# Hand-off of the expert hidden layer between the Tensor and Scalar engines in the attention phase, counted per PSUM bank

A Trainium2 kernel in raw Bass, reviewed for correctness before it was run.

## The reference

~~~python
import numpy as np
import jax
import jax.numpy as jnp
def _softmax(x, axis=-1):
    return jax.nn.softmax(x, axis=axis)
def _gelu(x):
    return jax.nn.gelu(x, approximate=True)
def _silu(x):
    return jax.nn.silu(x)
def _sigmoid(x):
    return jax.nn.sigmoid(x)
def _layernorm(x, axis=-1, eps=1e-05):
    m = jnp.mean(x, axis=axis, keepdims=True)
    v = jnp.var(x, axis=axis, keepdims=True)
    return (x - m) / jnp.sqrt(v + eps)
def _scatter_add(tgt, idx, src, axis=0):
    return tgt.at[idx].add(src)
def _segment_sum(src, seg, n):
    return jax.ops.segment_sum(src, seg, n)
kernel_name = 'mk_gnn_ffn_d2_gnn_r16_3b7cc6'
def setup_inputs(seed: int=0):
    np.random.seed(seed)
    _w = jnp.asarray
    def _rec_inputs():
        import jax
        import jax.numpy as jnp
        _gk = jax.random.key(seed)
        x = -0.0003713 + 1 * jax.random.normal(jax.random.fold_in(_gk, 1), (6250, 256), jnp.float32)
        src = jax.random.randint(jax.random.fold_in(_gk, 2), (100000,), 0, 6250, jnp.int32)
        dst = jax.random.randint(jax.random.fold_in(_gk, 3), (100000,), 0, 6250, jnp.int32)
        _o = jnp.argsort(dst, stable=True)
        src = src[_o]
        dst = dst[_o]
        edge_type_16 = jax.random.randint(jax.random.fold_in(_gk, 13), (100000,), 0, 16, jnp.int32)
        edge_weight1 = jax.random.uniform(jax.random.fold_in(_gk, 14), (100000, 1), jnp.float32, 0.0, 0.999998)
        return (x, src, dst, edge_type_16, edge_weight1)
    x, src, dst, edge_type_16, edge_weight1 = _rec_inputs()
    def _L0_gnn_setup():
        import jax, jax.numpy as jnp
        import numpy as np
        N_NODES = 3125
        N_EDGES = 100000
        H_SIZE = 256
        HEADS = 8
        HEAD_DIM = H_SIZE // HEADS
        NEG_SLOPE = 0.2
        key = jax.random.key(seed)
        k_x, k_e, k_w, k_as, k_ad, k_b = jax.random.split(key, 6)
        x = jax.random.normal(k_x, (N_NODES, H_SIZE), dtype=jnp.float32)
        edge_index = jax.random.randint(k_e, (2, N_EDGES), 0, N_NODES, dtype=jnp.int64)
        scale = 1.0 / np.sqrt(H_SIZE)
        W = jax.random.normal(k_w, (H_SIZE, HEADS, HEAD_DIM), dtype=jnp.float32) * scale
        att_src = jax.random.normal(k_as, (HEADS, HEAD_DIM), dtype=jnp.float32) * scale
        att_dst = jax.random.normal(k_ad, (HEADS, HEAD_DIM), dtype=jnp.float32) * scale
        bias = jnp.zeros((H_SIZE,), dtype=jnp.float32)
        return {'x': x, 'edge_index': edge_index, 'W': W, 'att_src': att_src, 'att_dst': att_dst, 'bias': bias}
    _L0_gnn_all = _L0_gnn_setup()
    _L0_gnn_in = {k: v for k, v in _L0_gnn_all.items() if k in ('W', 'att_src', 'att_dst', 'bias')}
    del _L0_gnn_all
    def _L0_ffn_setup():
        import jax, jax.numpy as jnp
        import numpy as np
        B, K, D = (512, 16, 256)
        E = 32
        H = int(D * 0.25)
        key = jax.random.key(seed)
        ks = jax.random.split(key, 7)
        d_rs = D ** (-0.5)
        h_rs = H ** (-0.5)
        x = jax.random.normal(ks[0], (B, K, D), dtype=jnp.float32)
        router_w = jax.random.uniform(ks[1], (E, D), jnp.float32, -d_rs, d_rs)
        router_b = jax.random.uniform(ks[2], (E,), jnp.float32, -d_rs, d_rs)
        W1 = jax.random.uniform(ks[3], (E, D, H), jnp.float32, -h_rs, h_rs)
        b1 = jax.random.uniform(ks[4], (E, H), jnp.float32, -h_rs, h_rs)
        W2 = jax.random.uniform(ks[5], (E, H, D), jnp.float32, -d_rs, d_rs)
        b2 = jax.random.uniform(ks[6], (E, D), jnp.float32, -d_rs, d_rs)
        return {'x': x, 'router_w': router_w, 'router_b': router_b, 'W1': W1, 'b1': b1, 'W2': W2, 'b2': b2}
    _L0_ffn_all = _L0_ffn_setup()
    _L0_ffn_in = {k: v for k, v in _L0_ffn_all.items() if k in ('router_w', 'router_b', 'W1', 'b1', 'W2', 'b2')}
    del _L0_ffn_all
    def _L1_gnn_setup():
        import jax, jax.numpy as jnp
        import numpy as np
        N_NODES = 1250
        N_EDGES = 20000
        NUM_RELS = 16
        IN_FEAT = 256
        OUT_FEAT = 256
        key = jax.random.key(seed)
        k_h, k_w, k_n, k_s, k_d, k_r = jax.random.split(key, 6)
        h = jax.random.normal(k_h, (N_NODES, IN_FEAT), dtype=jnp.float32)
        weight = jax.random.normal(k_w, (NUM_RELS, IN_FEAT, OUT_FEAT), dtype=jnp.float32)
        norm = jax.random.uniform(k_n, (N_EDGES, 1), dtype=jnp.float32)
        src = jax.random.randint(k_s, (N_EDGES,), 0, N_NODES, dtype=jnp.int32)
        dst = jax.random.randint(k_d, (N_EDGES,), 0, N_NODES, dtype=jnp.int32)
        rel_type = jax.random.randint(k_r, (N_EDGES,), 0, NUM_RELS, dtype=jnp.int32)
        return {'h': h, 'weight': weight, 'norm': norm, 'src': src, 'dst': dst, 'rel_type': rel_type}
    _L1_gnn_all = _L1_gnn_setup()
    _L1_gnn_in = {k: v for k, v in _L1_gnn_all.items() if k in ('weight',)}
    del _L1_gnn_all
    def _L1_ffn_setup():
        import math
        import jax, jax.numpy as jnp
        import numpy as np
        CAPACITY_FACTOR = 1.25
        TOP_K = 2
        LN_EPS = 1e-05
        def _layer_norm(x, gamma, beta):
            mu = jnp.mean(x, axis=-1, keepdims=True)
            var = jnp.var(x, axis=-1, keepdims=True)
            return (x - mu) * jax.lax.rsqrt(var + LN_EPS) * gamma + beta
        key = jax.random.key(seed)
        ks = jax.random.split(key, 4)
        B, S, D, F, E = (8, 256, 256, 512, 8)
        x = jax.random.normal(ks[0], (B, S, D), dtype=jnp.float32)
        Wr = jax.random.normal(ks[1], (D, E), dtype=jnp.float32) / np.sqrt(D)
        br = jnp.zeros((E,), jnp.float32)
        W1 = jax.random.normal(ks[2], (E, D, F), dtype=jnp.float32) / np.sqrt(D)
        b1 = jnp.zeros((E, F), jnp.float32)
        W2 = jax.random.normal(ks[3], (E, F, D), dtype=jnp.float32) / np.sqrt(F)
        b2 = jnp.zeros((E, D), jnp.float32)
        gamma = jnp.ones((D,), jnp.float32)
        beta = jnp.zeros((D,), jnp.float32)
        return {'x': x, 'Wr': Wr, 'br': br, 'W1': W1, 'b1': b1, 'W2': W2, 'b2': b2, 'gamma': gamma, 'beta': beta}
    _L1_ffn_all = _L1_ffn_setup()
    _L1_ffn_in = {k: v for k, v in _L1_ffn_all.items() if k in ('Wr', 'br', 'W1', 'b1', 'W2', 'b2', 'gamma', 'beta')}
    del _L1_ffn_all
    return {'x': x, 'src': src, 'dst': dst, 'edge_type_16': edge_type_16, 'edge_weight1': edge_weight1, 'L0_gnn_W': _L0_gnn_in['W'], 'L0_gnn_att_src': _L0_gnn_in['att_src'], 'L0_gnn_att_dst': _L0_gnn_in['att_dst'], 'L0_gnn_bias': _L0_gnn_in['bias'], 'L0_ffn_router_w': _L0_ffn_in['router_w'], 'L0_ffn_router_b': _L0_ffn_in['router_b'], 'L0_ffn_W1': _L0_ffn_in['W1'], 'L0_ffn_b1': _L0_ffn_in['b1'], 'L0_ffn_W2': _L0_ffn_in['W2'], 'L0_ffn_b2': _L0_ffn_in['b2'], 'L1_gnn_weight': _L1_gnn_in['weight'], 'L1_ffn_Wr': _L1_ffn_in['Wr'], 'L1_ffn_br': _L1_ffn_in['br'], 'L1_ffn_W1': _L1_ffn_in['W1'], 'L1_ffn_b1': _L1_ffn_in['b1'], 'L1_ffn_W2': _L1_ffn_in['W2'], 'L1_ffn_b2': _L1_ffn_in['b2'], 'L1_ffn_gamma': _L1_ffn_in['gamma'], 'L1_ffn_beta': _L1_ffn_in['beta']}
def reference(x, src, dst, edge_type_16, edge_weight1, L0_gnn_W, L0_gnn_att_src, L0_gnn_att_dst, L0_gnn_bias, L0_ffn_router_w, L0_ffn_router_b, L0_ffn_W1, L0_ffn_b1, L0_ffn_W2, L0_ffn_b2, L1_gnn_weight, L1_ffn_Wr, L1_ffn_br, L1_ffn_W1, L1_ffn_b1, L1_ffn_W2, L1_ffn_b2, L1_ffn_gamma, L1_ffn_beta):
    import jax
    import jax.numpy as jnp
    def _L0_gnn_ref(x, edge_index, W, att_src, att_dst, bias):
        import jax, jax.numpy as jnp
        import numpy as np
        N_NODES = 3125
        N_EDGES = 100000
        H_SIZE = 256
        HEADS = 8
        HEAD_DIM = H_SIZE // HEADS
        NEG_SLOPE = 0.2
        N = x.shape[0]
        h = jnp.einsum('nf,fhd->nhd', x, W)
        a_src = jnp.sum(h * att_src, axis=-1)
        a_dst = jnp.sum(h * att_dst, axis=-1)
        src = edge_index[0]
        dst = edge_index[1]
        e = jax.nn.leaky_relu(a_src[src] + a_dst[dst], NEG_SLOPE)
        e_max = jax.ops.segment_max(e, dst, num_segments=N)
        e_exp = jnp.exp(e - e_max[dst])
        denom = jax.ops.segment_sum(e_exp, dst, num_segments=N)
        alpha = e_exp / (denom[dst] + 1e-16)
        msg = h[src] * alpha[:, :, None]
        out = jax.ops.segment_sum(msg, dst, num_segments=N)
        out = out.reshape(N, -1) + bias
        return jax.nn.relu(out)
    def _L0_ffn_ref(x, router_w, router_b, W1, b1, W2, b2):
        import jax, jax.numpy as jnp
        import numpy as np
        B, K, D = (512, 16, 256)
        E = 32
        H = int(D * 0.25)
        xf = x.reshape(-1, D)
        logits = xf @ router_w.T + router_b
        idx = jnp.argmax(logits, axis=-1)
        w1t = jnp.take(W1, idx, axis=0)
        h = jnp.einsum('nd,ndh->nh', xf, w1t) + jnp.take(b1, idx, axis=0)
        h = jax.nn.relu(h)
        w2t = jnp.take(W2, idx, axis=0)
        out = jnp.einsum('nh,nhd->nd', h, w2t) + jnp.take(b2, idx, axis=0)
        out = jax.nn.relu(out)
        return out.reshape(x.shape)
    def _L1_gnn_ref(h, weight, norm, src, dst, rel_type):
        import jax, jax.numpy as jnp
        import numpy as np
        N_NODES = 1250
        N_EDGES = 20000
        NUM_RELS = 16
        IN_FEAT = 256
        OUT_FEAT = 256
        transformed = jnp.einsum('ni,rio->rno', h, weight)
        msg = transformed[rel_type, src] * norm
        out = jax.ops.segment_sum(msg, dst, num_segments=h.shape[0])
        return out
    def _L1_ffn_ref(x, Wr, br, W1, b1, W2, b2, gamma, beta):
        import math
        import jax, jax.numpy as jnp
        import numpy as np
        CAPACITY_FACTOR = 1.25
        TOP_K = 2
        LN_EPS = 1e-05
        def _layer_norm(x, gamma, beta):
            mu = jnp.mean(x, axis=-1, keepdims=True)
            var = jnp.var(x, axis=-1, keepdims=True)
            return (x - mu) * jax.lax.rsqrt(var + LN_EPS) * gamma + beta
        B, S, D = x.shape
        E = Wr.shape[1]
        N = B * S
        K = TOP_K
        logits = jnp.mean(x, axis=1) @ Wr + br
        routing_weights = jax.nn.softmax(logits, axis=-1)
        capacity = float(math.ceil(N * CAPACITY_FACTOR / E))
        expected_loads = routing_weights.sum(axis=0) * (N / B)
        scale = jnp.where(expected_loads > capacity, capacity / expected_loads, 1.0)
        routing_weights = jax.nn.softmax(routing_weights * scale, axis=-1)
        rw_tok = jnp.broadcast_to(routing_weights[:, None, :], (B, S, E)).reshape(N, E)
        top_w, top_i = jax.lax.top_k(rw_tok, K)
        top_w = jax.nn.softmax(top_w, axis=-1)
        xf = x.reshape(N, D)
        h = jax.nn.gelu(jnp.einsum('nd,edf->enf', xf, W1) + b1[:, None, :], approximate=False)
        y = jnp.einsum('enf,efd->end', h, W2) + b2[:, None, :]
        w_dense = jnp.zeros((N, E), x.dtype).at[jnp.arange(N)[:, None], top_i].add(top_w)
        out = jnp.einsum('ne,end->nd', w_dense, y).reshape(B, S, D)
        out = _layer_norm(out + x, gamma, beta)
        return out
    edge_index = jnp.stack([src, dst])
    x = x + _L0_gnn_ref(_layernorm(x, axis=-1), edge_index, L0_gnn_W, L0_gnn_att_src, L0_gnn_att_dst, L0_gnn_bias)
    x = x + _L0_ffn_ref(_layernorm(x, axis=-1)[None], L0_ffn_router_w, L0_ffn_router_b, L0_ffn_W1, L0_ffn_b1, L0_ffn_W2, L0_ffn_b2)[0]
    x = x + _L1_gnn_ref(_layernorm(x, axis=-1), L1_gnn_weight, edge_weight1, src, dst, edge_type_16)
    x = x + _L1_ffn_ref(_layernorm(x, axis=-1)[None], L1_ffn_Wr, L1_ffn_br, L1_ffn_W1, L1_ffn_b1, L1_ffn_W2, L1_ffn_b2, L1_ffn_gamma, L1_ffn_beta)[0]
    return x
_drawn_inputs = setup_inputs
def setup_inputs(seed=0):
    import zlib
    import numpy as np
    out = dict(_drawn_inputs(seed))
    spreads = {'L0_gnn_bias': (0.0, 0.1),
     'L1_ffn_br': (0.0, 0.493),
     'L1_ffn_b1': (0.0, 2.0),
     'L1_ffn_b2': (0.0, 2.0),
     'L1_ffn_gamma': (1.0, 0.6),
     'L1_ffn_beta': (0.0, 2.0)}
    factors = {'L0_ffn_b1': 5.785, 'L1_ffn_Wr': 4.835, 'L1_ffn_W1': 5.496, 'L1_ffn_W2': 4.943}
    for name, (base, spread) in spreads.items():
        noise = np.random.default_rng([zlib.crc32(name.encode()), seed]).standard_normal(out[name].shape)
        drawn = base * np.exp(spread * noise) if base else spread * noise
        out[name] = jnp.asarray(drawn.astype(out[name].dtype))
    for name, factor in factors.items():
        out[name] = (out[name] * factor).astype(out[name].dtype)
    return out
~~~

## The kernel before

This version failed with a data race:

~~~text
PsumBankConflict: PSUM bank conflict (core 0): Activation READ(bank2) and the earlier PE WRITE(bank2) both use PSUM bank 2, partitions 0-31, and nothing orders them: the earlier instruction is PE instruction #239 and engine Activation is only synchronized with PE instructions through #237. Two engines may not access one 2048-byte PSUM bank within the same 32-partition quadrant at the same time, reads included and whether or not their bytes overlap (here partitions 0-127 on PE and 0-127 on Activation): the bank is one single-ported RAM per partition and the hardware does not arbitrate. On trn2 the NEFF runs to completion and NRT reports TRAINIUM_NC_ERROR_TYPE_PSUM_COLLISION (NRT_EXEC_COMPLETED_WITH_ERR, code 1004), a colliding read can return corrupted data and a colliding Activation or DVE write is mostly dropped; measured for every pairing of a PE write, an Activation read or write and a DVE read or write in one block, clean across quadrants and across banks. Order the two with a semaphore wait, or put them on different banks. (neuron-cc's scheduler fences such pairs, in a pass concourse does not run; Tile serializes the accesses to each PSUM bank.)
Prior Instruction I-3137 :  PE Matmult out=[dt.float32@bank2_set+256:[[512, 128], [1, 256]]] in=[dt.float32@mo_xt_set+256:[[512, 128], [1, 256]], dt.float32@mo_w1_set+2176:[[4096, 128], [1, 128]]] start_tensor_calc=False stop_tensor_calc=False tile_size=(128, 128) tile_position=(0, 0) 
[cut]
~~~

Parts that the change does not touch are left out, as marked.

~~~python
from contextlib import ExitStack, contextmanager
import concourse.bass as bass
import concourse.mybir as mybir
F32 = mybir.dt.float32
BF16 = mybir.dt.bfloat16
I32 = mybir.dt.int32
U32 = mybir.dt.uint32
ALU = mybir.AluOpType
ACT = mybir.ActivationFunctionType
AX = mybir.AxisListType.X
P = 128
N_NODES, N_EDGES, D = 6250, 100000, 256
NT = -(-N_NODES // P)
NP = NT * P
HEADS, HEAD_DIM = 8, 32
HW = HEAD_DIM + 1
HROW = HEADS * HW
RELS = 16
KD = D // P
EPS = 1e-5
C_ADST, C_START, C_DEG, C_ID, REC = D, D + HEADS, D + HEADS + 1, D + HEADS + 2, D + HEADS + 4
CHUNKS = -(-N_EDGES // P)
CG = -(-CHUNKS // P)
STRIP = CHUNKS
EP = P * STRIP
WIN = 32
SLICE = 23
SLICES = STRIP // SLICE
JCOL = 4
COLS = [2 * JCOL] + [JCOL] * (WIN // JCOL - 2)
SLOTS = len(COLS)
AT = [sum(COLS[:s]) for s in range(SLOTS)]
# ... lines 33 to 35 left out
LAST = SLOTS - 1
assert sum(COLS) == sum(COLS1) == WIN and COLS[LAST] == JCOL
DBINS = 64
E0, H0 = 32, 64
E1, H1 = 8, 512
CAPACITY = float(-(-N_NODES * 5 // (4 * E1)))
NEVER = -3e38
LOWEST = -1e38
U = 7
assert U * U == NT and SLICES * SLICE == STRIP
class Chain:
    def __init__(self, p, eng, sem):
# ... lines 48 to 50 left out
    def total(self):
        return self.base + self.n
    def __call__(self, ins, alone=False):
        ins.then_inc(self.sem, 1)
        self.n += 1
# ... lines 56 to 60 left out
class Program:
    def __init__(self, nc, ctx, a):
        self.nc, self.ctx, self.a = nc, ctx, a
        self.in_use = []
        self.bank = [ctx.enter_context(nc.psum_tensor(f"bank{i}", [P, 512], F32)) for i in range(8)]
# ... lines 66 to 84 left out
        self.h_table = nc.dram_tensor("h_table", (NP, HROW), F32, kind="Internal").ap()
        self.windows = nc.dram_tensor("windows", (EP, 2 * WIN), F32, kind="Internal").ap()
        self.records = nc.dram_tensor("records", (NP, REC), F32, kind="Internal").ap()
        self.transformed = nc.dram_tensor("transformed", (NP * RELS, D), F32, kind="Internal").ap()
    def alone(self, eng):
        eng.sem_inc(self.passed, 1)
    def keep(self, name, shape, dt):
        return self.ctx.enter_context(self.nc.sbuf_tensor(name, shape, dt))
    def sem(self, name):
        self.in_use.append(self.nc.alloc_semaphore(name))
# ... lines 95 to 111 left out
class Front:
    LAG = 2
    def __init__(self, p, ctx, name):
        nc = p.nc
        self.p = p
        self.xn = [ctx.enter_context(nc.sbuf_tensor(f"{name}_xn{u}", [P, D], F32)) for u in range(U)]
        self.xt = [ctx.enter_context(nc.sbuf_tensor(f"{name}_xt{u}", [P, D], F32)) for u in range(U)]
        self.stats = ctx.enter_context(nc.sbuf_tensor(f"{name}_stats", [P, NT, 6], F32))
        self.varied, self.rooted, self.normed, self.turned, self.copied = (
            p.sem(f"{name}_{x}") for x in ("varied", "rooted", "normed", "turned", "copied"))
    def moments(self, dve, chain, row=None):
# ... lines 123 to 126 left out
        chain(dve.reciprocal(ms[:, :, 3], ms[:, :, 2]))
    def root(self, act, known=False):
        ms = self.p.ms
        if not known:
            act.wait_ge(self.varied, 1)
        act.activation(ms[:, :, 2], ms[:, :, 1], ACT.Sqrt, bias=self.p.eps[:, 0:1]).then_inc(self.rooted, 1)
    def norm(self, dve, x, g, u):
        ms = self.p.ms
# ... lines 135 to 149 left out
    def start(self, eng, *sems):
        for s in sems:
            eng.sem_inc(s, U)
    def scalar_loop(self, act, used, store=None):
        self.root(act)
        self.start(act, self.copied)
        with act.Fori(0, U) as i:
            for u in range(U if store is None else U + self.LAG):
                if u < U:
                    self.copy(act, i * U + u, u, used)
                if store is not None and u >= self.LAG:
                    store(i * U + (u - self.LAG), u - self.LAG)
def done(g):
# ... lines 163 to 182 left out
def search_and_project(p: Program):
    nc, a = p.nc, p.a
    with p.phase() as ctx:
        def sb(n, s, d):
            return ctx.enter_context(nc.sbuf_tensor(n, s, d))
# ... lines 188 to 194 left out
        BY_VECTOR = 24
# ... lines 196 to 234 left out
        EARLY, BY_POOL = 14, 24
# ... lines 236 to 265 left out
        def _(pool):
# ... lines 267 to 288 left out
            pool.wait_ge(key_ready, 1)
            def slices(lo, hi):
                for q in range(lo, hi):
                    if q >= 2:
                        pool.wait_ge(wide_out[q % 2], 16 * (q // 2))
# ... lines 294 to 309 left out
        def _(dve):
# ... lines 311 to 320 left out
            for h in range(2):
                lo, hi = h * 4, min(4 * h + 4, CG)
                dve.wait_ge(piv_done, hi)
                chain(dve.tensor_copy(pivots[:, lo * P:hi * P], p.bank[h][:, 0:(hi - lo) * P]))
            chain(dve.tensor_scalar(edge_of[:], p.node[:, BY_VECTOR:], -0.5, None, ALU.add))
            dve.sem_inc(pivots_ready, 1)
            before = chain.total()
            with dve.Fori(0, BY_VECTOR) as t:
# ... lines 329 to 374 left out
            dve.tensor_tensor(hot[:], spread(bin_[:], 2, [P, NT, DBINS]), spread(p.count[:], 1, [P, NT, DBINS]),
                              ALU.is_equal).then_inc(hot_ready, 1)
            for lo, hi in halves:
                for g in range(lo, hi):
                    dve.wait_ge(counts_done, g + 1)
                    for n, to in enumerate((within, total)):
                        dve.tensor_copy(to[:, g * U:(g + 1) * U, :].rearrange("q t b -> q (t b)"),
                                        p.bank[2 * (g - lo) + n][:, 0:U * DBINS]).then_inc(counts_out, 1)
            dve.wait_ge(counts_out, 2 * U)
            rank_steps(dve, chain, hot[:], within, total, cum, base, within, rank[:], DBINS)
            dve.tensor_copy(rank_i[:], rank[:]).then_inc(rank_ready, 1)
        @block.tensor
        def _(pe):
# ... lines 388 to 410 left out
            pe.wait_ge(start_ready, 1)
            pe.matmul(p.bank[0][:, 0:NT], shift[:, 0, :], start[:, 0:NT], start=True, stop=False)
            pe.matmul(p.bank[0][:, 0:NT], shift[:, 1, :], start[:, 1:NT + 1], start=False, stop=True).then_inc(next_done, 1)
            pe.wait_ge(hot_ready, 1)
            for lo, hi in halves:
                if lo:
                    pe.wait_ge(counts_out, 2 * lo)
                for g in range(lo, hi):
                    rows = hot[:, g * U:(g + 1) * U, :].rearrange("q t b -> q (t b)")
                    pe.matmul(p.bank[2 * (g - lo)][:, 0:U * DBINS], p.earlier[:], rows, start=True, stop=True)
                    pe.matmul(p.bank[2 * (g - lo) + 1][:, 0:U * DBINS], p.onesb[:], rows, start=True, stop=True)\
                      .then_inc(counts_done, 1)
        @block.scalar
        def _(act):
            act.wait_ge(p.ready, 1)
            act.wait_ge(pivots_ready, 1)
            for t in range(NT + 1 - BY_VECTOR):
                if t >= 1:
                    act.wait_ge(signs_done, t)
                act.activation(sign_out[:], pivots[:], ACT.Sign, scale=-1.0, bias=edge_of[:, t:t + 1],
                               accum_out=signs[:, t:t + 1]).then_inc(signs_done, 1)
            rows = p.h_table.rearrange("(t q) c -> t q c", q=P)
            for u in range(U):
                act.sem_inc(h_stored[u], 16)
            def store(g, u):
                act.wait_ge(h_ready, done(g))
                act.dma_start(rows[bass.ds(g, 1)].rearrange("o q c -> (o q) c"), hrow[u][:]).then_inc(h_stored[u], 16)
            front.scalar_loop(act, h_psum, store)
            for q in range(BY_POOL, SLICES):
                act.wait_ge(wide_ready, q)
                act.wait_ge(wide_out[q % 2], 16 * (q // 2))
                for n in range(2):
                    ins = act.activation(wide[q % 2][:, :, n * WIN:(n + 1) * WIN], windows_of(q, n), ACT.Copy)
                ins.then_inc(wide_ready, 1)
def load_windows(p, pool, landed):
    for t in range(NT):
        pool.indirect_dma_start(out=p.win[:, t, :], out_offset=None, in_=p.windows[:],
                                in_offset=bass.IndirectOffsetOnAxis(ap=p.start_i[:, t:t + 1], axis=0)).then_inc(landed, 16)
def in_order(eng, n, item, last=None, slots=SLOTS, s=0):
    item(s)
    if s + 1 < slots:
        with eng.If(n > s + 1):
            in_order(eng, n, item, last, slots, s + 1)
        if last is not None:
            with eng.Else():
                last(s)
    elif last is not None:
        last(s)
def tile_row(p, g, lo=0, hi=D):
    return p.rec[:, bass.ds(g, 1), lo:hi].rearrange("q o d -> q (o d)")
def attention(p: Program):
    nc, a = p.nc, p.a
    PAIRS, SHARED = NT // 2, WIN // 2
    WIDTH = 2 * WIN - SHARED
    BLOCKS = E0 * H0 // P
    PT = 2 * P
    BIG = 2.0 ** 100
    with p.phase() as ctx:
        def sb(n, s, d):
            return ctx.enter_context(nc.sbuf_tensor(n, s, d))
        most = sb("most", [NT, 1], F32)
        most_i = sb("most_i", [1, NT], I32)
        row = sb("row", [1, 3, NT], F32)
        until_i = sb("until_i", [1, NT], I32)
        bias = sb("gat_bias", [P, D], F32)
        key = sb("gat_key", [P, WIN], I32)
        idx = [sb(f"gat_idx{u}", [P, WIN], I32) for u in range(2)]
        rows = sb("gat_rows", [P, WIDTH, HROW], F32)
        score = sb("gat_score", [P, 1 + WIN, HEADS], F32)
        place = sb("gat_place", [P, 2, WIN], F32)
        mask = sb("gat_mask", [P, WIN], F32)
        top = sb("gat_top", [P, 2, HEADS], F32)
        acc = sb("gat_acc", [P, HROW], F32)
        inv = sb("gat_inv", [P, 2, HEADS], F32)
        o = sb("gat_o", [P, D], F32)
        t_pos = sb("t_pos", [P, 3], F32)
        t_at_i = sb("t_at_i", [P, 1], I32)
        t_win = sb("t_win", [P, 2 * WIN], F32)
        t_key = sb("t_key", [P, JCOL], I32)
        t_idx_i = sb("t_idx_i", [P, JCOL], I32)
        t_mask = sb("t_mask", [P, JCOL], F32)
        t_buf = sb("t_buf", [P, JCOL, HROW], F32)
        t_score = sb("t_score", [P, JCOL * HEADS + HEADS], F32)
        t_max = sb("t_max", [P, HEADS], F32)
        t_fade = sb("t_fade", [P, HEADS], F32)
        t_acc = sb("t_acc", [P, HROW], F32)
        w1 = sb("mo_w1", [P, KD, E0 * H0], F32)
        w2 = sb("mo_w2", [P, BLOCKS, D], F32)
        b1_rows = sb("mo_b1_rows", [BLOCKS, P], F32)
        b1 = sb("mo_b1", [P, BLOCKS], F32)
        b2 = sb("mo_b2", [E0, D], F32)
        rw = sb("mo_rw", [E0, D], F32)
        rwt = sb("mo_rwt", [P, KD, E0], F32)
        rb = sb("mo_rb", [P, E0], F32)
        other = sb("mo_other", [E0, E0, H0], BF16)
        identb = sb("mo_identb", [P, P], BF16)
        stats = sb("mo_stats", [P, 2, 6], F32)
        mom = sb("mo_mom", [P, 2, 4], F32)
# ... lines 509 to 511 left out
        xn = sb("mo_xn", [P, 2, D], F32)
        xt = sb("mo_xt", [P, KD, PT], F32)
        logits = sb("mo_logits", [P, 2, E0], F32)
        best = sb("mo_best", [P, 2, 8], F32)
        best_i = sb("mo_best_i", [P, 2, 8], U32)
        expert = sb("mo_expert", [P, 2], F32)
        hot = sb("mo_hot", [P, 2, E0], BF16)
        nots = sb("mo_nots", [E0, PT], BF16)
        ones = sb("mo_ones", [E0, PT], F32)
        ht = sb("mo_ht", [P, BLOCKS, PT], F32)
        bias_in, start_ready, wins_in = (p.sem(x) for x in ("gat_bias_in", "gat_start_ready", "gat_wins_in"))
        turned, most_ready, row_done, tables = (p.sem(x) for x in ("deg_turned", "most_ready", "row_done", "tables"))
# ... lines 524 to 529 left out
        w_in, set_turned, set_ready, other_ready = (p.sem(f"mo_{x}") for x in ("w_in", "set_turned", "set_ready", "other_ready"))
        varied, rooted, warmed, normed, x_turned, copied, routed, chosen, one_turned, hot_ready, hidden, relued, made, taken = (
            p.sem(f"mo_{x}") for x in ("varied", "rooted", "warmed", "normed", "x_turned", "copied", "routed", "chosen",
                                       "one_turned", "hot_ready", "hidden", "relued", "made", "taken"))
        choosing, norming, ending = (p.sem(f"mo_{x}") for x in ("choosing", "norming", "ending"))
        block = ctx.enter_context(nc.Block())
# ... lines 536 to 541 left out
        def column(u, j):
            return WIDTH - 1 - j if u else j
        def columns(u, lo, hi):
            return rows[:, WIDTH - hi:WIDTH - lo, :] if u else rows[:, lo:hi, :]
        LAG = 3
        def in_pairs(eng, tile, ahead=0):
# ... lines 548 to 554 left out
        def _(sp):
            flat = a["L0_gnn_bias"]
            sp.dma_start(bias[:], bass.AP(tensor=flat.tensor, offset=0, ap=[[0, P], [1, D]])).then_inc(bias_in, 16)
            sp.dma_start(rw[:], a["L0_ffn_router_w"]).then_inc(w_in, 16)
            sp.dma_start(rb[:], bass.AP(tensor=a["L0_ffn_router_b"].tensor, offset=0, ap=[[0, P], [1, E0]])).then_inc(w_in, 16)
# ... lines 560 to 589 left out
                            .then_inc(gathered[u], 16)
                in_order(pool, n1, gather, slots=SLOTS1)
                with pool.If(n > SLOTS):
                    c0 = tail_base(pool, t)
                    with pool.Fori(SLOTS, n) as k:
                        c = c0 + k - SLOTS
                        pool.wait_ge(t_at, c + 1)
                        p.alone(pool)
                        pool.indirect_dma_start(out=t_win[:], out_offset=None, in_=p.windows[:],
                                                in_offset=bass.IndirectOffsetOnAxis(ap=t_at_i[:, 0:1], axis=0)).then_inc(t_window, 16)
                        pool.wait_ge(t_idx, c + 1)
                        p.alone(pool)
                        for j in range(JCOL):
                            pool.indirect_dma_start(out=t_buf[:, j, :], out_offset=None, in_=p.h_table[:],
                                                    in_offset=bass.IndirectOffsetOnAxis(ap=t_idx_i[:, j:j + 1], axis=0))\
                                .then_inc(t_rows, 16)
                        pool.wait_ge(t_done, c + 1)
                        p.alone(pool)
            pool.wait_ge(tables, 1)
            in_pairs(pool, tile)
            tile(PAIRS, 0, 2 * PAIRS)
        @block.scalar
        def _(act):
            act.wait_ge(tables, 1)
            def exps(i, u, t):
                n = items(act, t)
                act.wait_ge(scores_ready, t + 1)
                p.alone(act)
                act.activation(columns(u, 0, WIN).rearrange("q j c -> q (j c)")[:, HEAD_DIM::HW],
                               score[:, 1:, :].rearrange("q j h -> q (j h)"), ACT.Exp).then_inc(p_ready, 1)
                with act.If(n > SLOTS):
                    c0 = tail_base(act, t)
                    with act.Fori(SLOTS, n) as k:
                        act.wait_ge(t_scores, c0 + k - SLOTS + 1)
                        act.activation(t_buf[:].rearrange("q j c -> q (j c)")[:, HEAD_DIM::HW], t_score[:, 0:JCOL * HEADS], ACT.Exp)
                        act.activation(t_fade[:], t_score[:, JCOL * HEADS:], ACT.Exp).then_inc(t_p, 1)
            def root(g, tiles):
                act.wait_ge(varied, g + 1)
                p.alone(act)
                act.activation(mom[:, 0:tiles, 2], mom[:, 0:tiles, 1], ACT.Sqrt, bias=p.eps[:, 0:1]).then_inc(rooted, 1)
                act.activation(warm[:], p.eps[:], ACT.Exp)
            def copy(g, tiles):
                act.wait_ge(hidden, g * BLOCKS + 1)
                act.wait_ge(x_turned, g + 2)
                p.alone(act)
                act.activation(xt[:, :, 0:tiles * P], p.bank[0][:].rearrange("q (k c) -> q k c", k=KD)[:, :, 0:tiles * P],
                               ACT.Copy).then_inc(copied, 1)
            def one_hot(g, tiles):
                act.wait_ge(made, 2 * g + 1)
                act.wait_ge(one_turned, g + 2)
                p.alone(act)
                act.activation(nots[:, 0:tiles * P], p.bank[1][0:E0, P:P + tiles * P], ACT.Copy, bias=-1.0)
                act.activation(ones[:, 0:tiles * P], p.bank[1][0:E0, P:P + tiles * P], ACT.Copy).then_inc(hot_ready, 1)
            def relus(g, tiles, lo, hi):
                for b in range(lo, hi):
                    act.wait_ge(hidden, g * BLOCKS + b + 2)
                    p.alone(act)
                    act.activation(ht[:, b, 0:tiles * P], p.bank[2 + b // 2 % 2][:, b % 2 * PT:b % 2 * PT + tiles * P], ACT.Relu,
                                   bias=b1[:, b:b + 1]).then_inc(relued, 1)
            act.wait_ge(set_ready, 1)
            def tile(i, u, t, past=LAG):
                exps(i, u, t)
                if u == 0:
                    if past >= 1:
                        root(i - 1, 2)
                    if past >= 2:
                        one_hot(i - 2, 2)
                        relus(i - 2, 2, 0, BLOCKS // 2)
                else:
                    if past >= 2:
                        relus(i - 2, 2, BLOCKS // 2, BLOCKS)
                    if past >= 1:
                        copy(i - 1, 2)
            in_pairs(act, tile, LAG)
            exps(PAIRS, 0, 2 * PAIRS)
            root(PAIRS - 1, 2)
            one_hot(PAIRS - 2, 2)
            relus(PAIRS - 2, 2, 0, BLOCKS)
            copy(PAIRS - 1, 2)
            root(PAIRS, 1)
            one_hot(PAIRS - 1, 2)
            relus(PAIRS - 1, 2, 0, BLOCKS)
            copy(PAIRS, 1)
            one_hot(PAIRS, 1)
            relus(PAIRS, 1, 0, BLOCKS)
        @block.tensor
        def _(pe):
            pe.transpose(p.bank[0][0:NT, 0:P], p.rec[:, :, C_DEG], p.ident[:]).then_inc(turned, 1)
            pe.wait_ge(most_ready, 1)
            pe.matmul(p.bank[1][0:1, 0:NT], most[:], p.ident[0:NT, 0:NT], start=True, stop=True).then_inc(row_done, 1)
            pe.wait_ge(w_in, 16 * 7)
            for k in range(KD):
                pe.transpose(p.bank[2][:, k * E0:(k + 1) * E0], rw[:, k * P:(k + 1) * P], p.ident[0:E0, 0:E0])
            pe.transpose(p.bank[3][:, 0:BLOCKS], b1_rows[:], p.ident[0:BLOCKS, 0:BLOCKS]).then_inc(set_turned, 1)
            pe.wait_ge(set_ready, 1)
            pe.wait_ge(other_ready, 1)
            pe.wait_ge(tables, 1)
            for s in (x_turned, routed, one_turned, hidden, made):
                pe.sem_inc(s, 1)
            def turn(g, tiles):
                pe.wait_ge(copied, g + 1)
                pe.wait_ge(normed, g + 2)
                for u in range(tiles):
                    for k in range(KD):
                        ins = pe.transpose(p.bank[0][:, k * PT + u * P:k * PT + (u + 1) * P], xn[:, u, k * P:(k + 1) * P], p.ident[:])
                ins.then_inc(x_turned, 1)
            def route(g, tiles):
                pe.wait_ge(chosen, g + 1)
                pe.wait_ge(copied, g + 2)
                for u in range(tiles):
                    for k in range(KD):
                        ins = pe.matmul(p.bank[1][:, u * E0:(u + 1) * E0], xt[:, k, u * P:(u + 1) * P], rwt[:, k, :],
                                        start=(k == 0), stop=(k == KD - 1))
                ins.then_inc(routed, 1)
            def one_turn(g, tiles):
                pe.wait_ge(hot_ready, g + 1)
                pe.wait_ge(chosen, g + 2)
                for u in range(tiles):
                    ins = pe.matmul(p.bank[1][0:E0, P + u * P:P + (u + 1) * P], hot[:, u, :], identb[:], start=True, stop=True)
                ins.then_inc(one_turned, 1)
            def into(g, tiles):
                pe.wait_ge(hot_ready, g + 2)
                for b in range(BLOCKS):
                    pe.wait_ge(relued, g * BLOCKS + b + 1)
                    to = p.bank[2 + b // 2 % 2][:, b % 2 * PT:b % 2 * PT + tiles * P]
                    for k in range(KD):
                        pe.matmul(to, w1[:, k, b * P:(b + 1) * P], xt[:, k, 0:tiles * P], start=(k == 0), stop=False)
                    pe.matmul(to, other[:].rearrange("o e h -> o (e h)")[:, b * P:(b + 1) * P], nots[:, 0:tiles * P],
                              start=False, stop=True).then_inc(hidden, 1)
            def outof(g, u):
                pe.wait_ge(taken, 2 * g + u + 1)
                for b in range(BLOCKS):
                    if u == 0:
                        pe.wait_ge(relued, g * BLOCKS + b + 5)
                    pe.matmul(p.bank[4 + u][:, 0:D], ht[:, b, u * P:(u + 1) * P], w2[:, b, :], start=(b == 0), stop=False)
                pe.matmul(p.bank[4 + u][:, 0:D], ones[:, u * P:(u + 1) * P], b2[:], start=False, stop=True).then_inc(made, 1)
            turn(0, 2)
            route(0, 2)
            with pe.Fori(0, PAIRS - 1) as g:
                one_turn(g, 2)
                into(g, 2)
                turn(g + 1, 2)
                outof(g, 0)
                route(g + 1, 2)
                outof(g, 1)
            one_turn(PAIRS - 1, 2)
            into(PAIRS - 1, 2)
            turn(PAIRS, 1)
            outof(PAIRS - 1, 0)
            route(PAIRS, 1)
            outof(PAIRS - 1, 1)
            one_turn(PAIRS, 1)
            into(PAIRS, 1)
            outof(PAIRS, 0)
        @block.vector
        def _(dve):
            chain = Chain(p, dve, setup)
            chain(dve.tensor_copy(p.id_i[:], p.rec[:, :, C_ID]))
            dve.tensor_copy(p.start_i[:], p.rec[:, :, C_START]).then_inc(start_ready, 1)
            dve.wait_ge(turned, 1)
            dve.tensor_reduce(most[:], p.bank[0][0:NT, 0:P], AX, ALU.max).then_inc(most_ready, 1)
            dve.wait_ge(row_done, 1)
            for cols, to in ((COLS, row[:, 0, :]), (COLS1, row[:, 1, :])):
                chain(dve.tensor_scalar(most_i[:], p.bank[1][0:1, 0:NT], float(cols[1] - 1), None, ALU.add))
                chain(dve.tensor_scalar(most_i[:], most_i[:], cols[1].bit_length() - 1, None, ALU.arith_shift_right))
                chain(dve.tensor_scalar(to, most_i[:], 1.0 - cols[0] // cols[1], 1.0, ALU.add, ALU.max))
            chain(dve.tensor_copy(p.items1[:], row[:, 1, :]))
            chain(dve.tensor_copy(p.items[:], row[:, 0, :]))
            chain(dve.tensor_scalar(row[:, 1, :], row[:, 1, :], float(SLOTS1), 16.0 * COLS1[1], ALU.min, ALU.mult))
            chain(dve.tensor_scalar(row[:, 1, :], row[:, 1, :], 16.0 * (COLS1[0] - COLS1[1]), None, ALU.add))
            chain(dve.memset(most_i[:], 0))
            for u in range(2):
                chain(dve.tensor_tensor_scan(row[:, 2, u::2], row[:, 1, u::2], most_i[:, u::2], 0.0, ALU.add, ALU.add))
            chain(dve.tensor_copy(until_i[:], row[:, 2, :]))
            chain(dve.tensor_scalar(row[:, 0, :], row[:, 0, :], -float(SLOTS), 0.0, ALU.add, ALU.max))
            chain(dve.memset(row[:, 1, :], 0.0))
            chain(dve.tensor_tensor_scan(row[:, 2, :], row[:, 0, :], row[:, 1, :], 0.0, ALU.add, ALU.add))
            chain(dve.tensor_tensor(row[:, 2, :], row[:, 2, :], row[:, 0, :], ALU.subtract))
            chain(dve.tensor_copy(p.tails[:], row[:, 2, :]))
            chain(dve.memset(p.win[:, NT, :], 0.0))
            chain(dve.memset(rows[:], 0.0))
            chain(dve.memset(score[:], LOWEST))
            chain(dve.tensor_copy(identb[:], p.ident[:]))
            dve.tensor_scalar(other[:], spread(p.ident[0:E0, 0:E0], 2, [E0, E0, H0]), BIG, None, ALU.mult).then_inc(other_ready, 1)
            dve.wait_ge(set_turned, 1)
            chain(dve.tensor_copy(rwt[:].rearrange("q k e -> q (k e)"), p.bank[2][:, 0:KD * E0]))
            dve.tensor_copy(b1[:], p.bank[3][:, 0:BLOCKS]).then_inc(set_ready, 1)
            dve.wait_ge(wins_in, 16 * NT)
            for u in range(2):
                chain(dve.tensor_copy(key[:], p.win[:, u, 0:WIN]))
                chain(dve.tensor_scalar(idx[u][:], key[:], RELS.bit_length() - 1, None, ALU.arith_shift_right))
                dve.sem_inc(idx_ready[u], 1)
            dve.sem_inc(summed, 2)
            for s in (normed, chosen):
                dve.sem_inc(s, 1)
            dve.sem_inc(copied, 1)
            dve.sem_inc(hot_ready, 1)
            dve.sem_inc(relued, 4)
            dve.sem_inc(taken, 2)
            dve.sem_inc(tables, 1)
            dve.wait_ge(placed, 1)
            dve.wait_ge(bias_in, 16)
            dve.wait_ge(w_in, 16 * 7)
            chain, chain_k = Chain(p, dve, step), Chain(p, dve, t_steps)
            chain_c, chain_n, chain_e = Chain(p, dve, choosing), Chain(p, dve, norming), Chain(p, dve, ending)
            STEPS, TAIL_STEPS, CHOOSE_STEPS, NORM_STEPS, END_STEPS = 13, 12, 6, 1, 4
            def heads(ap):
                return ap.rearrange("q (h c) -> q h c", h=HEADS)
            def choose(g, tiles):
                chain_c.at(g * CHOOSE_STEPS)
                dve.wait_ge(routed, g + 2)
                p.alone(dve)
                chain_c(dve.tensor_tensor(logits[:, 0:tiles, :], p.bank[1][:, 0:tiles * E0].rearrange("q (u e) -> q u e", e=E0),
                                          spread(rb[:], 1, [P, tiles, E0]), ALU.add), True)
                for u in range(tiles):
                    chain_c(dve.max(best[:, u, :], logits[:, u, :]), True)
                    chain_c(dve.max_index(best_i[:, u, :], best[:, u, :], logits[:, u, :]), True)
                chain_c(dve.tensor_copy(expert[:, 0:tiles], best_i[:, 0:tiles, 0]))
                dve.wait_ge(one_turned, g + 1)
                p.alone(dve)
                dve.tensor_tensor(hot[:, 0:tiles, :], spread(expert[:, 0:tiles], 2, [P, tiles, E0]),
                                  spread(p.count[:, 0:E0], 1, [P, tiles, E0]), ALU.is_equal).then_inc(chosen, 1)
            def norm(g, tiles):
                chain_n.at(g * NORM_STEPS)
                dve.wait_ge(x_turned, g + 1)
                dve.wait_ge(rooted, g + 1)
                p.alone(dve)
                chain_n(dve.reciprocal(mom[:, 0:tiles, 3], mom[:, 0:tiles, 2]))
                for u in range(tiles):
                    ins = dve.tensor_scalar(xn[:, u, :], tile_row(p, 2 * g + u), mom[:, u, 0:1], mom[:, u, 3:4], ALU.subtract, ALU.mult)
                ins.then_inc(normed, 1)
            def finish(g, tiles):
                chain_e.at(g * END_STEPS)
                for u in range(tiles):
                    x = tile_row(p, 2 * g + u)
                    dve.wait_ge(made, 2 * g + u + 2)
                    p.alone(dve)
                    dve.scalar_tensor_tensor(x, p.bank[4 + u][:, 0:D], 0.0, x, ALU.max, ALU.add).then_inc(taken, 1)
                    dve.wait_ge(taken, 2 * g + u + 3)
                    p.alone(dve)
# ... lines 830 to 833 left out
            def tile(i, u, t, past=LAG):
# ... lines 835 to 930 left out
                chain(dve.tensor_tensor(heads(o[:]), heads(acc[:])[:, :, 0:HEAD_DIM], spread(inv[:, 1, :], 2, [P, HEADS, HEAD_DIM]), ALU.mult))
                chain(dve.tensor_tensor(o[:], o[:], bias[:], ALU.add))
                x = tile_row(p, t)
                chain(dve.scalar_tensor_tensor(x, o[:], 0.0, x, ALU.max, ALU.add), True)
# ... lines 935 to 947 left out
def transform(p: Program):
    nc, a = p.nc, p.a
    GROUPS, QUARTERS, SLOTS_T = RELS // 2, RELS // 4, 7
    QW = 4 * D
    with p.phase() as ctx:
        def sb(n, s, d):
            return ctx.enter_context(nc.sbuf_tensor(n, s, d))
# ... lines 955 to 1044 left out
def relations(p: Program):
    nc, a = p.nc, p.a
    with p.phase() as ctx:
        def sb(n, s, d):
            return ctx.enter_context(nc.sbuf_tensor(n, s, d))
# ... lines 1050 to 1116 left out
        def _(dve):
# ... lines 1118 to 1124 left out
            for s in range(SLOTS1):
                dve.sem_inc(used[s], 1)
            chain_s = [Chain(p, dve, x) for x in steps_s]
            chain_k, chain_m = Chain(p, dve, t_steps), Chain(p, dve, steps_m)
            TAIL_STEPS = 7
# ... lines 1130 to 1174 left out
def choose_two(p: Program):
    nc, a = p.nc, p.a
    with p.phase() as ctx:
        def sb(n, s, d):
            return ctx.enter_context(nc.sbuf_tensor(n, s, d))
# ... lines 1180 to 1215 left out
        def _(act):
            act.activation(p.ms[:, :, 2], p.ms[:, :, 1], ACT.Sqrt, bias=p.eps[:, 0:1]).then_inc(rooted, 1)
            for n, (out, in_) in enumerate(((e, logit), (s, q), (one[:, 6:7], one[:, 5:6]))):
                act.wait_ge(exp_ready, n + 1)
# ... lines 1220 to 1269 left out
def feed_forward(p: Program):
    nc, a = p.nc, p.a
    G, PAIRS = 4, NT // 8
    assert PAIRS * 2 * G + 1 == NT
    F = H1 // P
    EF = 2 * F
    with p.phase() as ctx:
        def sb(n, s, d):
            return ctx.enter_context(nc.sbuf_tensor(n, s, d))
        w1 = sb("ff_w1", [P, 2, KD, H1], F32)
        w2 = sb("ff_w2", [P, EF, D], F32)
        b1_rows = sb("ff_b1_rows", [EF, P], F32)
        b1 = sb("ff_b1", [P, EF], F32)
        b2 = sb("ff_b2", [P, 2, D], F32)
        gb = sb("ff_gb", [P, 2, D], F32)
# ... lines 1285 to 1291 left out
        at = [sb(f"ff_at{j}", [P, 1], I32) for j in range(G)]
        w_in, scaled, normed, turned, copied, hidden, gelued, out_done, taken, varied, rooted, finished, steps, setup = (
            p.sem(f"ff_{x}") for x in ("w_in", "scaled", "normed", "turned", "copied", "hidden", "gelued",
                                       "out_done", "taken", "varied", "rooted", "finished", "steps", "setup"))
        steps_b = p.sem("ff_steps_b")
# ... lines 1297 to 1299 left out
        END = 2 * PAIRS
# ... lines 1301 to 1311 left out
        def _(pe):
            for s in (turned, hidden, out_done):
                pe.sem_inc(s, U)
            pe.wait_ge(w_in, 16 * 10)
            pe.transpose(p.bank[6][:, 0:EF], b1_rows[:], p.ident[0:EF, 0:EF]).then_inc(b1_turned, 1)
            def into(g, slot, tiles):
# ... lines 1318 to 1325 left out
                for ef in range(EF):
                    pe.wait_ge(gelued, done(g * EF + ef - 4))
                    for k in range(KD):
                        ins = pe.matmul(p.bank[2 + ef % 4][:, 0:tiles * P], w1[:, ef // F, k, (ef % F) * P:(ef % F + 1) * P],
                                        xt[slot][:, k, 0:tiles * P], start=(k == 0), stop=(k == KD - 1))
                    ins.then_inc(hidden, 1)
            def outof(g, slot, tiles):
                pe.wait_ge(gelued, done(g * EF + (EF - 1)))
# ... lines 1334 to 1352 left out
        def _(act):
            for s in (copied, gelued, rooted):
                act.sem_inc(s, U)
            act.wait_ge(b1_ready, 1)
            def group(g, slot, tiles):
# ... lines 1358 to 1363 left out
                for ef in range(EF):
                    act.wait_ge(hidden, done(g * EF + ef))
                    act.activation(gt[slot][:, ef, 0:tiles * P], p.bank[2 + ef % 4][:, 0:tiles * P], ACT.Gelu,
                                   bias=b1[:, ef:ef + 1]).then_inc(gelued, 1)
            def roots(g, n, tiles):
                act.wait_ge(varied, done(g))
                act.activation(ms[n][:, 0:tiles, 2], ms[n][:, 0:tiles, 1], ACT.Sqrt, bias=p.eps[:, 0:1]).then_inc(rooted, 1)
            group(0, 0, G)
            group(1, 1, G)
# ... lines 1373 to 1397 left out
        def _(dve):
            first = Chain(p, dve, setup)
            for s in (normed, taken, varied, finished):
                dve.sem_inc(s, U)
            dve.wait_ge(w_in, 16 * 10)
            dve.wait_ge(b1_turned, 1)
            dve.tensor_copy(b1[:], p.bank[6][:, 0:EF]).then_inc(b1_ready, 1)
            for ef in range(EF):
                dve.tensor_scalar(w2[:, ef, :], w2[:, ef, :], p.two_w[:, ef // F:ef // F + 1], None, ALU.mult).then_inc(scaled, 1)
# ... lines 1407 to 1420 left out
            KA, KB = 1 + 2 * G, 4
# ... lines 1422 to 1484 left out
_INS = ["x", "src", "dst", "edge_type_16", "edge_weight1", "L0_gnn_W", "L0_gnn_att_src", "L0_gnn_att_dst", "L0_gnn_bias",
# ... lines 1486 to 1496 left out
def kernel(**inputs):
# ... lines 1498 to 1500 left out
    arrays = layout(inputs)
    nc = bacc.Bacc("TRN2", target_bir_lowering=False, num_devices=1)
    aps = {n: nc.dram_tensor(n, v.shape, mybir.dt.from_np(v.dtype), kind="ExternalInput").ap() for n, v in arrays.items()}
    aps["out"] = nc.dram_tensor("out", (NP, D), F32, kind="ExternalOutput").ap()
# ... lines 1505 to 1508 left out
~~~

## The change

The first expert layer writes sixteen 128-row hidden blocks per pair of node tiles, two blocks to each PSUM bank, alternating between banks 2 and 3. The change makes the bank the unit of exchange. The Tensor engine signals `hidden` once both blocks of a bank are written, and the Scalar engine then runs two Relu passes and signals `relued` once. The waits in `copy`, `relus`, `into` and `outof`, and the initial credit on `relued`, are rescaled from blocks to banks so that no bank is read while it is being written.

~~~diff
--- before.py
+++ after.py
@@ -462,8 +462,9 @@
     nc, a = p.nc, p.a
     PAIRS, SHARED = NT // 2, WIN // 2
     WIDTH = 2 * WIN - SHARED
     BLOCKS = E0 * H0 // P
+    BANKS = BLOCKS // 2
     PT = 2 * P
     BIG = 2.0 ** 100
     with p.phase() as ctx:
         def sb(n, s, d):
@@ -628,9 +629,9 @@
                 p.alone(act)
                 act.activation(mom[:, 0:tiles, 2], mom[:, 0:tiles, 1], ACT.Sqrt, bias=p.eps[:, 0:1]).then_inc(rooted, 1)
                 act.activation(warm[:], p.eps[:], ACT.Exp)
             def copy(g, tiles):
-                act.wait_ge(hidden, g * BLOCKS + 1)
+                act.wait_ge(hidden, g * BANKS + 1)
                 act.wait_ge(x_turned, g + 2)
                 p.alone(act)
                 act.activation(xt[:, :, 0:tiles * P], p.bank[0][:].rearrange("q (k c) -> q k c", k=KD)[:, :, 0:tiles * P],
                                ACT.Copy).then_inc(copied, 1)
@@ -640,39 +641,42 @@
                 p.alone(act)
                 act.activation(nots[:, 0:tiles * P], p.bank[1][0:E0, P:P + tiles * P], ACT.Copy, bias=-1.0)
                 act.activation(ones[:, 0:tiles * P], p.bank[1][0:E0, P:P + tiles * P], ACT.Copy).then_inc(hot_ready, 1)
             def relus(g, tiles, lo, hi):
-                for b in range(lo, hi):
-                    act.wait_ge(hidden, g * BLOCKS + b + 2)
+                for k in range(lo, hi):
+                    act.wait_ge(hidden, g * BANKS + k + 2)
                     p.alone(act)
-                    act.activation(ht[:, b, 0:tiles * P], p.bank[2 + b // 2 % 2][:, b % 2 * PT:b % 2 * PT + tiles * P], ACT.Relu,
-                                   bias=b1[:, b:b + 1]).then_inc(relued, 1)
+                    for h in range(2):
+                        b = 2 * k + h
+                        ins = act.activation(ht[:, b, 0:tiles * P], p.bank[2 + k % 2][:, h * PT:h * PT + tiles * P], ACT.Relu,
+                                             bias=b1[:, b:b + 1])
+                    ins.then_inc(relued, 1)
             act.wait_ge(set_ready, 1)
             def tile(i, u, t, past=LAG):
                 exps(i, u, t)
                 if u == 0:
                     if past >= 1:
                         root(i - 1, 2)
                     if past >= 2:
                         one_hot(i - 2, 2)
-                        relus(i - 2, 2, 0, BLOCKS // 2)
+                        relus(i - 2, 2, 0, BANKS // 2)
                 else:
                     if past >= 2:
-                        relus(i - 2, 2, BLOCKS // 2, BLOCKS)
+                        relus(i - 2, 2, BANKS // 2, BANKS)
                     if past >= 1:
                         copy(i - 1, 2)
             in_pairs(act, tile, LAG)
             exps(PAIRS, 0, 2 * PAIRS)
             root(PAIRS - 1, 2)
             one_hot(PAIRS - 2, 2)
-            relus(PAIRS - 2, 2, 0, BLOCKS)
+            relus(PAIRS - 2, 2, 0, BANKS)
             copy(PAIRS - 1, 2)
             root(PAIRS, 1)
             one_hot(PAIRS - 1, 2)
-            relus(PAIRS - 1, 2, 0, BLOCKS)
+            relus(PAIRS - 1, 2, 0, BANKS)
             copy(PAIRS, 1)
             one_hot(PAIRS, 1)
-            relus(PAIRS, 1, 0, BLOCKS)
+            relus(PAIRS, 1, 0, BANKS)
         @block.tensor
         def _(pe):
             pe.transpose(p.bank[0][0:NT, 0:P], p.rec[:, :, C_DEG], p.ident[:]).then_inc(turned, 1)
             pe.wait_ge(most_ready, 1)
@@ -709,19 +713,22 @@
                 ins.then_inc(one_turned, 1)
             def into(g, tiles):
                 pe.wait_ge(hot_ready, g + 2)
                 for b in range(BLOCKS):
-                    pe.wait_ge(relued, g * BLOCKS + b + 1)
+                    if b % 2 == 0:
+                        pe.wait_ge(relued, g * BANKS + b // 2 + 1)
                     to = p.bank[2 + b // 2 % 2][:, b % 2 * PT:b % 2 * PT + tiles * P]
                     for k in range(KD):
                         pe.matmul(to, w1[:, k, b * P:(b + 1) * P], xt[:, k, 0:tiles * P], start=(k == 0), stop=False)
-                    pe.matmul(to, other[:].rearrange("o e h -> o (e h)")[:, b * P:(b + 1) * P], nots[:, 0:tiles * P],
-                              start=False, stop=True).then_inc(hidden, 1)
+                    ins = pe.matmul(to, other[:].rearrange("o e h -> o (e h)")[:, b * P:(b + 1) * P], nots[:, 0:tiles * P],
+                                    start=False, stop=True)
+                    if b % 2 == 1:
+                        ins.then_inc(hidden, 1)
             def outof(g, u):
                 pe.wait_ge(taken, 2 * g + u + 1)
                 for b in range(BLOCKS):
-                    if u == 0:
-                        pe.wait_ge(relued, g * BLOCKS + b + 5)
+                    if u == 0 and b % 2 == 0:
+                        pe.wait_ge(relued, g * BANKS + b // 2 + 3)
                     pe.matmul(p.bank[4 + u][:, 0:D], ht[:, b, u * P:(u + 1) * P], w2[:, b, :], start=(b == 0), stop=False)
                 pe.matmul(p.bank[4 + u][:, 0:D], ones[:, u * P:(u + 1) * P], b2[:], start=False, stop=True).then_inc(made, 1)
             turn(0, 2)
             route(0, 2)
@@ -783,9 +790,9 @@
             for s in (normed, chosen):
                 dve.sem_inc(s, 1)
             dve.sem_inc(copied, 1)
             dve.sem_inc(hot_ready, 1)
-            dve.sem_inc(relued, 4)
+            dve.sem_inc(relued, 2)
             dve.sem_inc(taken, 2)
             dve.sem_inc(tables, 1)
             dve.wait_ge(placed, 1)
             dve.wait_ge(bias_in, 16)
~~~

## The check

The check is the build for the chip, then a run in the instruction-level simulator with its race detector on. The run must end, and the outputs must be finite and agree with the reference within bounds. The ways it can end:

A. it passes
B. a data race: two accesses to the same memory (SBUF, PSUM or DRAM) that nothing orders, a PSUM bank conflict among them
C. a semaphore race: a wait that different increments can meet, or an increment or clear that is not ordered with a wait and can change what the wait sees
D. deadlock or hang: instructions wait on each other for ever, whether the build finds the cycle, the simulator stops, or the run times out
E. NaN or inf turns up in an output or on the way
F. wrong values: finite, but they differ from the reference by more than the check allows
G. a read of memory that was never written or still holds another tile's data, or an access out of bounds
H. the build refuses the kernel: no space, an operand or instruction that the hardware rules do not allow, or a check of the builder such as low-precision accumulation
I. the chip stops the program with an error

## The review, before the run

**Constants.** `BLOCKS` = 32·64/128 = 16 and `BANKS` = 8. Bank step k owns blocks 2k and 2k+1. `into` uses `p.bank[2 + b // 2 % 2]` and `relus` uses `p.bank[2 + k % 2]`, which are the same bank. The column offsets `b % 2 * PT` and `h * PT` also agree.

**`hidden`, PE to ACT.** The base is 1 from `pe.sem_inc(s, 1)`, and each odd block adds 1. After step k of trip g the value is 8g+k+2, which is exactly what `act.wait_ge(hidden, g * BANKS + k + 2)` asks. The increment sits on the last matmul of the odd block, and matmuls complete in order, so it covers the even block too. The reported overlap, PE on block 1 of bank 2 while ACT reads block 0, is now ordered.

**`relued`, ACT to PE.** The base is 2. `into` waits for 8g+k+1, so 8g+k−1 Relu pairs are complete, the last with index 8g+k−2. That is the previous user of the same bank. Across the trip boundary, k=0 needs step 6 of trip g−1 and k=1 needs step 7. The increment is on the second activation, and ACT is a strict FIFO, so the first read is covered.

**`outof`.** The wait is 8g+k+3 = 2+8g+k+1, so Relu pair k of this trip is complete before `ht[:, 2k]` and `ht[:, 2k+1]` are read. The u=1 pass follows u=0 on PE and needs no wait.

**`copy`.** `hidden >= 8g+1` means `into(g-1)` has finished with `xt`. For g=0 the base satisfies it.

**Reuse of `ht`, `nots`, `ones`.** `one_hot(g)` waits `made >= 2g+1`, which is base 1 plus both `outof` passes of every earlier pair. `relus(g)` follows it on ACT.

**Accumulation.** Both blocks of a bank use `start=(k == 0)`. The PSUM page of the Trainium skill says this clears the written-bits of the whole bank but not its data. The even group has closed before the odd one opens, so nothing is lost.

**Other banks.**
- Bank 0: `turn(g)` waits `copied >= g+1`, so `copy(g-1)` has been read out.
- Bank 1: `into(g)` waits `hot_ready >= g+2` before `route(g+1)` can write, and `one_turn(g)` waits `chosen >= g+2`, after DVE has read the logits.
- Banks 4 and 5: `taken >= 2g+u+1` with base 2 means `finish(g-1)` has read bank 4+u.
- Set-up reads of banks 2 and 3 by DVE are closed by `set_ready`, on which both PE and ACT wait.

**Deadlock.** The first half, `relus(g, 0, 4)`, needs steps 0 to 3. Step 2 needs Relu pair 0 and step 3 needs pair 1, so ACT and PE advance alternately. With the first half drained, PE can run through step 5, block 11, the same lead as sixteen half-banks with credit 4 gave. The order against `exps`, `root` and `copy` is unchanged.

**Tail.** ACT finishes `relus` for g = 22, 23 and 24 over the full range 0 to 8. PE runs `into(23)` and `into(24)`. Counts end at `hidden` = 1+200 and `relued` = 2+200. With `tiles=1`, both sides use 128 columns at each half.

**Semaphore races.** DVE adds the `relued` base before `tables`, and ACT waits for `tables`. After that only ACT increments `relued`, and only PE increments `hidden`.

**Numerics.** The matmul terms and their order within each accumulation group are unchanged. The −2^100 mask still gives an exact zero after Relu.

**Least trust.** The DVE `tile` body and the `in_pairs` driver are not visible. The earlier run stopped at the first Relu of pair 0, so the steady loop of the paired schedule and the later phases have no run behind them here. A second unordered access or a wait cycle in the DVE order of `choose`, `norm` and `finish` is the main residual risk. A use of `hidden` or `relued` in unseen code would also be stale, though nothing visible suggests one.

Chances: A 70%, B 10%, C 3%, D 6%, E 1%, F 6%, G 2%, H 1%, I 1%.

Forecast: A

## The result

The version passed the check. It also gave the right result on a Trainium2 chip.

## Why

The earlier version decides what the fault was. Its PE instruction #239 wrote bank 2 at column 256 with `mo_w1` offset 2176, which is 2048 + 128. That is contraction half k=1 of block 1, the second half of the bank. Activation read the same bank while synchronized with PE only through #237.

The old `hidden` was raised after every block. Block 0's Relu could therefore start while block 1 was being filled. The two used different columns, but the PSUM page of the Trainium skill says that engines on one bank and quadrant collide whatever bytes they touch.

**PE write before ACT read.** `if b % 2 == 1: ins.then_inc(hidden, 1)` raises `hidden` once per bank, on the last matmul of the odd block. PE completes matmuls in order, so block 2k is covered too. From base 1, after bank step k of trip g `hidden` is 8g+k+2, the value in `act.wait_ge(hidden, g * BANKS + k + 2)`. An increment left on the even block with the same counts would have restored the conflict.

**ACT read before PE overwrite.** `ins.then_inc(relued, 1)` is attached to the second activation of the pair. From base 2, `pe.wait_ge(relued, g * BANKS + b // 2 + 1)` requires pairs through global index 8g+k−2, the last user of that bank. At k=0 of a later trip this is step 6 of the trip before, also in bank 2.

The base had to change from 4 to 2 with the unit. With 4 left in place, steps 2 and 3 could overwrite banks 2 and 3 before any Relu had read them. That is not run.

**Hidden rows before the second layer.** `pe.wait_ge(relued, g * BANKS + b // 2 + 3)` equals 2 + 8g + k + 1, so pair k of this trip is written.

A base of 1 would have hung here, which is also not run. In trip 0, ACT's eight pairs would bring `relued` to 9. PE's `outof(0, 0)` at b=14 would wait for 10. The next increment comes from `relus(1, ...)`, which stands after `one_hot(1, 2)` in ACT's order. That call waits for `made` to reach 3, and `made` gets there only after both `outof` passes of trip 0. PE and ACT would wait for each other.

**Progress with the split schedule.** ACT runs `relus` as steps 0–3, then 4–7 in the next half. After the first half of trip 0 `relued` is 6, so PE may go through step 5, block 11. The old counts, base 4 plus 8, also stopped at block 11, so the new unit leaves that lead unchanged.

**Other buffers.** `copy` waits for `hidden` at 8g+1, when `into(g-1)` has issued its last increment and `xt` is free. `one_hot` waits for `made` at 2g+1, so `ht` and `ones` have been read by both `outof` passes of the previous pair, and `nots` by the `into` that precedes them on PE.

**Values.** The two accumulation groups in a bank run one after the other. `start=(k == 0)` on block 2k+1 clears written-bits of the bank, but block 2k has already closed. Interleaving the two blocks would have made the first group overwrite its partial sum.

The pass covers the whole kernel, including lines left out above. It does not say which trip raised the old report, or how much time the coarser hand-off costs.

## On a chip

A simulator pass leaves open engine timing, which decides whether an unordered pair of PSUM accesses meets in the same cycle; the PSUM page of the Trainium skill says the hardware does not arbitrate and that reads near the edge of an overlap can be wrong without an error. Here the order rests on semaphores in the code rather than on timing, and this version gave the right result on a Trainium2 chip.

## The review in hindsight

The forecast was right. The deciding step was the count on both semaphores: `hidden` "is 8g+k+2, which is exactly what" `relus` waits for, and `into` needing pairs through 8g+k−2, "the previous user of the same bank". It also carried the count across the trip boundary, checked the new base of 2 in `outof`, and compared the old and new lead at block 11, which answered the race and the hang as far as these two semaphores go.

One sentence claims more than was printed: "The earlier run stopped at the first Relu of pair 0". The report names block 1's matmul and an Activation read of bank 2, but the reading instruction is cut and no trip is given. Block 0's Relu fits the sync point; pair 0 is an inference. The forecast did not depend on it.

## What to carry to other kernels

When one bank and quadrant of PSUM holds two results and the producer does not wait between them for the first to be read, hand over the whole bank: put the producer's increment on the last instruction that writes it and the consumer's on the last instruction that reads it, since disjoint columns do not prevent a bank conflict. When the unit of a semaphore changes, rework every wait, every increment and the starting credit together, then check the counts at the first trip, across a trip boundary and at the last trip. Check also that a split consumer loop still lets the producer run far enough ahead.
